# A change to a kernel

A Trainium2 kernel in raw Bass. Each change is traced through the code before it is run; then its result is given, and at the end why.

## The inputs

From the reference program:

~~~python
kernel_name = 'mk_gnn_resnorm_d4_gnn_r64_4387b3'
~~~

The reference program's inputs, by name, type and shape:

~~~text
x: float32 [100000, 32]
src: int32 [25000]
dst: int32 [25000]
edge_attr_10: float32 [25000, 10]
edge_attr_3: float32 [25000, 3]
edge_weight: float32 [25000]
L1_gnn_fc1_w1: float32 [10, 16]
L1_gnn_fc1_w2: float32 [16, 512]
L1_gnn_fc2_w1: float32 [10, 16]
L1_gnn_fc2_w2: float32 [16, 384]
L3_gnn_laplacian_lambda_max: float32 [1]
L3_gnn_cheb_W: float32 [32, 96]
L3_gnn_cheb_b: float32 [32]
L3_gnn_gat_Wsrc: float32 [32, 32]
L3_gnn_gat_bsrc: float32 [32]
L3_gnn_gat_Wdst: float32 [32, 32]
L3_gnn_gat_bdst: float32 [32]
L3_gnn_gat_attn: float32 [1, 1, 32]
L3_gnn_gat_bias: float32 [32]
~~~

## The kernel

This version passes the check below. Parts that the changes do not touch are left out, as marked.

~~~python
import concourse.bass as bass
from concourse import mybir
from contextlib import ExitStack
def gnn_resnorm_kernel(nc, x, dst_ext, src_idx, ea10_t, ea3, ew, w1cat, fc1_w2, fc2_w2, lam,
                       cheb_wt, cheb_b, wsrc_t, bsrc, wdst_t, bdst, attn, gat_bias, out):
    fp32, i32, u8 = mybir.dt.float32, mybir.dt.int32, mybir.dt.uint8
    ALU = mybir.AluOpType
    ACT = mybir.ActivationFunctionType
    AX = mybir.AxisListType.X
    N, F = x.shape
    P = 128
    K = src_idx.shape[1]
    EP = P * K
    KF = K * F
    NONE = 200000
    EPS = 1e-5
    BIG = 1e30
    NP, NR = 125, N // 125
    ND = 10
    SPANS = ((0, 4), (4, 6), (6, 8), (8, 10))
    RC = NR // ND
    GC = 7
    KG = K // GC
    T1 = 7
    N1 = K // T1
    LC = 14
    LW = KF // LC
    H = w1cat.shape[1]
    HIN = w1cat.shape[0]
    W1C, W2C = fc1_w2.shape[1], fc2_w2.shape[1]
    WC = W1C + W2C
    S3 = 3.0 ** 0.5
    L0_ROUNDS = 10
    KC = 64
    FEW_MAX = KC
    XS_FIRST = 56
    XS_FILL = -(-(K - XS_FIRST) // (L0_ROUNDS - 1))
    EC = P * KC
    KCF = KC * F
    PACK = 32768
    L1_LINKS = 13
    node_tab = nc.dram_tensor("node_tab", [N, 2], fp32).ap()
    deg_tab = nc.dram_tensor("deg_tab", [N, 1], fp32).ap()
    out_tab = nc.dram_tensor("out_tab", [N + P, F], fp32).ap()
    few_tab = nc.dram_tensor("few_tab", [EC, F], fp32).ap()
    few_pos = nc.dram_tensor("few_pos", [EP, 1], fp32).ap()
    ids_tab = nc.dram_tensor("ids_tab", [P, 4 * K], fp32).ap()
    agg_tab = nc.dram_tensor("agg_tab", [EP, F], fp32).ap()
    x3_tab = nc.dram_tensor("x3_tab", [P, KF], fp32).ap()
    ctx = ExitStack()
    with ctx:
        def sb(name, shape, dt=fp32):
            return ctx.enter_context(nc.sbuf_tensor(name, shape, dt))
        def sem(name):
            return ctx.enter_context(nc.semaphore(name))
        gates = sb("gates", [P, K, 8])
        XS, XD, G, A, B, C = (sb(n, [P, KF]) for n in ("XS", "XD", "G", "A", "B", "C"))
        mask_f = sb("mask_f", [P, KF + 4], u8)
        U = sb("U", [P, 3 * T1 * P])
# ... lines 60 to 70 left out
        ptr = sb("ptr", [P, K], i32)
        s1, s2, s3 = (sb(n, [P, K]) for n in ("s1", "s2", "s3"))
        ident = sb("ident", [P, P])
        M = sb("M", [P, P])
        MT = sb("MT", [P, P])
# ... lines 76 to 79 left out
        c_attn = sb("c_attn", [P, F])
        cols = sb("cols", [P, 8])
        cb, bs_c, bd_c, lam_c, nre, rm1, rm2, nre2 = (cols[:, i:i + 1] for i in range(8))
        dst_i = U[:, 0:K + 2].bitcast(i32)
        src_i = U[:, 200:200 + K].bitcast(i32)
        node_row = U[:, 400:400 + 2 * K].rearrange("p (k c) -> p k c", c=2)
        ids = U[:, 1024:1024 + 4 * K]
        src_g, dst_g, add_to = (U[:, 1024 + K * i:1024 + K * (i + 1)].bitcast(i32) for i in range(3))
        srcf = U[:, 1024 + 3 * K:1024 + 4 * K]
        d = U[:, 2004:2004 + K + 2]
        seg_last = U[:, 2360:2360 + K]
        spare = U[:, 2210:2211]
        bcm = U[:, 2220:2220 + P]
        RN = NR
        fp16, bf16 = mybir.dt.float16, mybir.dt.bfloat16
        iota_c = G[:, 0:400].bitcast(fp16)
        iota_p = G[:, 400:464].bitcast(fp16)
        hot_c = [G[:, 464 + 400 * u:864 + 400 * u].bitcast(bf16) for u in range(2)]
        hot_p = [G[:, 1264 + 64 * u:1328 + 64 * u].bitcast(bf16) for u in range(2)]
        stage = G[0:NP, 1392:1392 + RN]
        iota_i = G[:, 1392:1392 + RN].bitcast(i32)
        iota_q = G[:, 2192:2192 + P].bitcast(i32)
        zeros = G[:, 3792:3792 + 1024]
        node_s = G[:, 5532:5532 + 2 * K]
        blank = A[0:NP, 0:2 * RN].rearrange("p (c w) -> p c w", w=2)
        few_w, few_acc, few_row = (B[:, KCF * i:KCF * (i + 1)] for i in range(3))
        few_g, few_c0 = (C[:, KCF * i:KCF * (i + 1)] for i in range(2))
        few_mask = C[:, 2 * KCF:2 * KCF + KCF // 4].bitcast(u8)
        gt = gates[:].rearrange("p k w -> p (k w)")
        MF = gt[:, 0:P]
        (f_key, f_int, f_ptr, f_edge, f_dst, f_seg, f_deg, f_live, f_same, f_place, f_pos, f_m1, f_cs1, f_end,
         f_tmp, f_next, f_src, f_low) = (gt[:, P + KC * i:P + KC * (i + 1)] for i in range(18))
        f_one = gt[:, P + 18 * KC:P + 18 * KC + 8]
        diag = sb("diag", [P, P])
        ones = sb("ones", [P, P])
        ea = U[0:HIN, 0:T1 * P]
        hid = U[0:H, T1 * P:2 * T1 * P]
        sums = U[:, 2 * T1 * P:2 * T1 * P + 2 * T1 * 64].rearrange("p (t g w) -> p t g w", g=8, w=8)
        BD = [U[:, P * i:P * (i + 1)] for i in range(5)]
        Wa, Wb, Wc = (U[:, P * i:P * (i + 1)] for i in range(5, 8))
        w1_sb = sb("w1_sb", [HIN, 2 * H])
        in48 = sb("in48", [P, 2 * T1, 48])
        vt = sb("vt", [P, 2 * T1, 3, 8])
        w2_sb = G[0:H, KF - WC:KF]
        psW = ctx.enter_context(nc.psum_tensor("psW", [P, 2, 1024], fp32))
        psH = ctx.enter_context(nc.psum_tensor("psH", [P, 1024], fp32))
        psC = ctx.enter_context(nc.psum_tensor("psC", [P, 512], fp32))
        def bank(i):
            return psW[:, i // 2, 512 * (i % 2):512 * (i % 2) + 512]
        def row(t):
            return t[:, 0:KF].rearrange("p (k f) -> p k f", f=F)
        def row_t(t):
            return t[:, 0:KF].rearrange("p (k f) -> p f k", f=F)
        def fm(t):
            return t[:, 0:KF].rearrange("p (f k) -> p f k", k=K)
        def over_f(s):
            return s.unsqueeze(2).broadcast_to([P, s.shape[1], F])
        def over_f_fm(s):
            return s.unsqueeze(1).broadcast_to([P, F, s.shape[1]])
# ... lines 139 to 153 left out
        out_zeroed = sem("out_zeroed")
# ... lines 155 to 160 left out
        diag_ready = sem("diag_ready")
        same_done = sem("same_done")
        ids_ready = sem("ids_ready")
        ids_stored = sem("ids_stored")
        ids_back = sem("ids_back")
        equal_ready = sem("equal_ready")
        merged_mm = sem("merged_mm")
        merged_ready = sem("merged_ready")
        added = sem("added")
# ... lines 170 to 189 left out
        got = [sem(f"got{i}") for i in range(GC)]
# ... lines 191 to 246 left out
        DX = [B[0:NP, u * RC * F:(u + 1) * RC * F] for u in range(2)]
        DN = [B[0:NP, 2 * RC * F + u * RC:2 * RC * F + (u + 1) * RC] for u in range(2)]
        DS = A[0:NP, 0:RC * F]
        DQ = A[0:NP, RC * F:2 * RC * F]
        block = ctx.enter_context(nc.Block())
        @block.sync
        def _(sp):
# ... lines 254 to 259 left out
                for c, v in ((cb, cheb_b), (bs_c, bsrc), (bd_c, bdst)):
                    sp.dma_start(c[F * i:F * (i + 1), :], v.unsqueeze(1)).then_inc(s_small, 16)
            sp.wait_ge(w1_blank, 1)
            sp.dma_start(w1_sb[:, 0:H], w1cat).then_inc(s_small, 16)
            sp.dma_start(ewt[:], ew).then_inc(s_small, 16)
            sp.dma_start(r3[:], ea3).then_inc(s_small, 16)
            sp.wait_ge(blank_ready, 2)
            sp.dma_start(node_tab.rearrange("(p c) w -> p (c w)", p=NP),
                         blank.rearrange("p c w -> p (c w)")).then_inc(node_stored, 16)
            sp.wait_ge(zeros_ready, 1)
            sp.dma_start(out_tab[0:N, :].rearrange("(p a r) f -> p a (r f)", p=NP, a=25),
                         zeros[0:NP, :].unsqueeze(1).broadcast_to([NP, 25, 1024])).then_inc(out_zeroed, 16)
            sp.dma_start(out_tab[N:N + P, :], zeros[:, 0:F]).then_inc(out_zeroed, 16)
            sp.dma_start(few_pos.rearrange("(p k) o -> p (k o)", p=P), zeros[:, 0:K]).then_inc(few_zeroed, 16)
            sp.dma_start(agg_tab.rearrange("(p a r) f -> p a (r f)", p=P, a=7),
                         zeros[:, 0:KF // 7].unsqueeze(1).broadcast_to([P, 7, KF // 7])).then_inc(few_zeroed, 16)
            sp.wait_ge(stage_ready, 1)
            sp.dma_start(deg_tab.rearrange("(p c) w -> p (c w)", p=NP), stage).then_inc(deg_stored, 16)
            def store_table(r):
                sp.wait_ge(table_ready, r + 1)
                sp.dma_start(agg_v, A[:]).then_inc(table_stored, 16)
            sp.wait_ge(ids_ready, 1)
            sp.dma_start(ids_tab, ids).then_inc(ids_stored, 16)
            sp.wait_ge(mode_ready, 1)
            few = sp.value_load(flag[0:1, 0:1], min_val=0, max_val=1)
            with sp.If(few > 0):
                with sp.Fori(0, L0_ROUNDS - 1) as i:
                    sp.wait_ge(f_table, i + 1)
                    sp.dma_start(few_tab.rearrange("(p k) f -> p (k f)", p=P), few_row).then_inc(f_stored, 16)
                sp.wait_ge(f_put, 16 * KC)
                sp.dma_start(A[:], agg_v).then_inc(f_back, 16)
            with sp.Else():
                with sp.Fori(0, L0_ROUNDS - 1) as i:
                    sp.wait_ge(g_table, i + 1)
                    sp.dma_start(agg_v, A[:]).then_inc(g_stored, 16)
# ... lines 295 to 299 left out
            with sp.Fori(0, N1 - 1) as n:
                sp.wait_ge(hid_mm, n + 1)
                sp.dma_start(ea, ea10_t[:, bass.ds(n * (T1 * P) + T1 * P, T1 * P)]).then_inc(ea_in, 16)
            store_table(1)
            sp.wait_ge(wts_blank, 1)
# ... lines 305 to 312 left out
            def load_dense(t):
                u = t % 2
                sp.dma_start(DX[u], x_v[:, t, :]).then_inc(x_in[u], 16)
                sp.dma_start(DN[u], node_v[:, t, :]).then_inc(x_in[u], 16)
            def dense_span(w):
# ... lines 318 to 332 left out
                sp.dma_start(out_v[:, t1 - 1, :], DX[(t1 - 1) % 2]).then_inc(dense_stored[(t1 - 1) % 2], 16)
            sp.wait_ge(added, 16 * K)
            dense_span(0)
            sp.wait_ge(x3_ready, 1)
# ... lines 337 to 347 left out
        def _(pool):
            for j, (sm, n) in enumerate(((hist_mm, 2), (hid_ready, 1), (wts_ready, 1), (ticked, 1),
                                         (w1_used[0], 1), (w1_used[1], 1), (w2_used[0], 1), (w2_used[1], 1))):
                nc.gpsimd.memset(tick[:, j:j + 1], 0.0).then_inc(sm, n)
            nc.gpsimd.memset(blank[:, :, 0], float(NONE)).then_inc(blank_ready, 1)
            nc.gpsimd.memset(blank[:, :, 1], 0.0).then_inc(blank_ready, 1)
            nc.gpsimd.memset(ident[:], 1.0).then_inc(iota_done, 1)
            nc.gpsimd.iota(iota_i, [[1, RN]], base=0, channel_multiplier=0).then_inc(c_iota, 1)
            nc.gpsimd.iota(iota_q, [[1, P]], base=0, channel_multiplier=0).then_inc(c_iota, 1)
            nc.gpsimd.iota(node_row[:, :, 0].bitcast(i32), [[1, K]], base=0, channel_multiplier=K).then_inc(c_iota, 1)
            nc.gpsimd.iota(f_place.bitcast(i32), [[1, KC]], base=1, channel_multiplier=KC).then_inc(c_iota, 1)
            nc.gpsimd.memset(MF, 1.0).then_inc(c_far, 1)
            nc.gpsimd.iota(spare.bitcast(i32), [[1, 1]], base=N, channel_multiplier=1).then_inc(c_iota, 1)
            nc.gpsimd.memset(zeros, 0.0).then_inc(zeros_ready, 1)
            nc.gpsimd.memset(ones[:], 1.0).then_inc(iota_done, 1)
            nc.gpsimd.memset(M[:], 1.0).then_inc(iota_done, 1)
            nc.gpsimd.memset(MT[:], 1.0).then_inc(iota_done, 1)
            pool.wait_ge(iota_done, 4)
            nc.gpsimd.affine_select(ident[:], ident[:], [[-1, P]], ALU.is_equal, 0.0, base=0,
# ... lines 367 to 369 left out
            pool.wait_ge(c_far, 1)
            nc.gpsimd.affine_select(MF, MF, [[1, P]], ALU.is_gt, 0.0, base=0, channel_multiplier=-1).then_inc(c_far, 1)
            nc.gpsimd.affine_select(MT[:], MT[:], [[-1, P]], ALU.is_gt, 0.0, base=0,
                                    channel_multiplier=1).then_inc(iota_done, 1)
            def gather(dst, table, idx, bound, k, w=F):
                return nc.gpsimd.indirect_dma_start(dst[:, k * w:(k + 1) * w], None, table,
                                                    bass.IndirectOffsetOnAxis(idx[:, k:k + 1], 0),
                                                    bounds_check=bound, oob_is_err=False)
            def scatter(table, src, idx, k, w=F):
                return nc.gpsimd.indirect_dma_start(table, bass.IndirectOffsetOnAxis(idx[:, k:k + 1], 0),
                                                    src[:, k * w:(k + 1) * w], None, bounds_check=N - 1,
                                                    oob_is_err=False)
# ... lines 382 to 387 left out
            for k in range(K):
                gather(node_s, node_tab, src_g, N - 1, k, 2).then_inc(node_s_got, 16)
            for k in range(K):
                gather(XD, x, dst_g, N - 1, k).then_inc(xd_got, 16)
            for k in range(XS_FIRST):
                gather(XS, x, src_g, N - 1, k).then_inc(xs_got, 16)
            pool.wait_ge(ptr_ready, 1)
            def gather_round(r, ticks):
                pool.wait_ge(ticked, r + ticks)
                pool.wait_ge(table_stored, r * 16 + 16)
                nc.gpsimd.tensor_tensor(tick[:, 8:9], ident[:, 0:1], ident[:, 0:1], ALU.add).then_inc(ticked, 1)
                for k in range(K):
                    gather(G, agg_tab, ptr, EP - 1, k).then_inc(got[k // KG], 16)
            pool.wait_ge(mode_ready, 1)
            few = pool.value_load(flag[0:1, 0:1], min_val=0, max_val=1)
            with pool.If(few > 0):
                pool.wait_ge(few_zeroed, 32)
                pool.wait_ge(f_seg_ready, 1)
                for r in range(KC):
                    nc.gpsimd.indirect_dma_start(few_pos, bass.IndirectOffsetOnAxis(f_seg.bitcast(i32)[:, r:r + 1], 0),
                                                 f_place[:, r:r + 1], None, bounds_check=EP - 1,
                                                 oob_is_err=False).then_inc(f_seg_put, 16)
                for r in range(KC):
                    gather(few_g, x, f_src.bitcast(i32), N - 1, r).then_inc(f_x_got, 16)
                pool.wait_ge(f_seg_put, 16 * KC)
                for r in range(KC):
                    gather(f_pos, few_pos, f_ptr.bitcast(i32), EP - 1, r, 1).then_inc(f_pos_got, 16)
                pool.wait_ge(f_pos_ready, 1)
                for i in range(L0_ROUNDS - 1):
                    pool.wait_ge(f_stored, i * 16 + 16)
                    for r in range(KC):
                        gather(few_g, few_tab, f_pos.bitcast(i32), EC - 1, r).then_inc(f_got[2 * r // KC], 16)
                    for k in range(XS_FIRST + XS_FILL * i, min(K, XS_FIRST + XS_FILL * (i + 1))):
                        gather(XS, x, src_g, N - 1, k).then_inc(xs_got, 16)
                pool.wait_ge(ticked, 1)
                nc.gpsimd.memset(tick[:, 8:9], 0.0).then_inc(ticked, L0_ROUNDS - 1)
                pool.wait_ge(f_exit, 1)
                for r in range(KC):
                    nc.gpsimd.indirect_dma_start(agg_tab, bass.IndirectOffsetOnAxis(f_seg.bitcast(i32)[:, r:r + 1], 0),
                                                 few_row[:, r * F:(r + 1) * F], None, bounds_check=EP - 1,
                                                 oob_is_err=False).then_inc(f_put, 16)
                pool.wait_ge(f_put, 16 * KC)
                nc.gpsimd.memset(tick[:, 9:10], 0.0).then_inc(table_stored, 16)
            with pool.Else():
                for k in range(XS_FIRST, K):
                    gather(XS, x, src_g, N - 1, k).then_inc(xs_got, 16)
                with pool.Fori(0, L0_ROUNDS - 1) as i:
                    pool.wait_ge(ticked, i + 1)
                    pool.wait_ge(g_stored, i * 16 + 16)
                    nc.gpsimd.tensor_tensor(tick[:, 8:9], ident[:, 0:1], ident[:, 0:1], ALU.add).then_inc(ticked, 1)
                    for k in range(K):
                        gather(G, agg_tab, ptr, EP - 1, k).then_inc(g_got[k // KG], 16)
            gather_round(0, L0_ROUNDS)
            pool.wait_ge(deg_stored, 16)
            pool.wait_ge(deg_idx_ready, 2)
            for n2, idx in ((n2d, s1), (n2s, s2)):
                for k in range(K):
                    gather(n2, deg_tab, idx[:].bitcast(i32), N - 1, k, 1).then_inc(deg_got, 16)
            pool.wait_ge(table_stored, 32)
            pool.wait_ge(ids_back, 16)
            pool.wait_ge(out_zeroed, 32)
            for k in range(K):
                gather(G, agg_tab, ptr, EP - 1, k).then_inc(got[k // KG], 16)
                pool.wait_ge(merged_ready, k + 1)
                if k:
                    pool.wait_ge(added, 16 * k)
                nc.gpsimd.indirect_dma_start(out_tab, bass.IndirectOffsetOnAxis(add_to[:, k:k + 1], 0),
                                             C[:, k * F:(k + 1) * F], None, bounds_check=N + P - 1,
                                             oob_is_err=True, compute_op=ALU.add).then_inc(added, 16)
            pool.wait_ge(added, 16 * K)
            for k in range(K):
                gather(C, out_tab, dst_g, N - 1, k).then_inc(out_d_got, 16)
            pool.wait_ge(dense_go, 1)
            for k in range(K):
                gather(G, out_tab, src_g, N - 1, k).then_inc(out_s_got[k // KG], 16)
            with pool.Fori(2, 6) as r:
                gather_round(r, L0_ROUNDS - 1)
            for u in range(2):
                pool.wait_ge(dense_stored[u], 16 * (ND // 2))
            for k in range(K):
                if k % KG == 0:
                    pool.wait_ge(res_ready, k // KG + 1)
                scatter(out, A, idx_last, k).then_inc(res_stored, 16)
        @block.tensor
        def _(pe):
            pe.wait_ge(iota_done, 7)
            for t in range(2):
                pe.wait_ge(bc_ready, t + 1)
                nc.tensor.matmul(psC[:, P * t:P * (t + 1)], bcm, ident[:], start=True, stop=True).then_inc(bc_done, 1)
            def carry(q, src, matrix, width=F):
                pe.wait_ge(scan_done, q + 1)
                rhs = fm(src)[:, :, K - 1] if matrix is M else fm(src)[:, :, 0]
                nc.tensor.matmul(psC[:, 0:F], matrix[:], rhs, start=True, stop=True).then_inc(carry_done, 1)
            def carry1(q, src, lhs):
                pe.wait_ge(scan_done, q + 1)
                nc.tensor.matmul(psC[:, 0:src.shape[1]], lhs, src, start=True, stop=True).then_inc(carry_done, 1)
            carry1(0, s1[:, K - 1:K], M[:])
            carry1(1, s1[:, 0:1], MT[:])
            pe.wait_ge(zeros_ready, 1)
            zb = zeros.bitcast(bf16)
            for o, w in ((0, 512), (512, RN - 512)):
                nc.tensor.matmul(psW[:, 0, o:o + w], zb[:, 0:P], zb[:, 0:w], start=True, stop=False,
                                 skip_group_check=True)
            with pe.Fori(0, K // 2) as i:
                for u in range(2):
                    pe.wait_ge(hots_ready, i * 2 + u + 1)
                    nc.tensor.matmul(psW[:, 0, 0:512], hot_p[u][:, 0:P], hot_c[u][:, 0:512], start=False,
                                     stop=False, skip_group_check=True)
                    nc.tensor.matmul(psW[:, 0, 512:RN], hot_p[u][:, 0:P], hot_c[u][:, 512:RN], start=False,
                                     stop=False, skip_group_check=True).then_inc(hist_mm, 1)
            for o, w in ((0, 512), (512, RN - 512)):
                mm = nc.tensor.matmul(psW[:, 0, o:o + w], zb[:, 0:P], zb[:, 0:w], start=False, stop=True,
                                      skip_group_check=True)
            mm.then_inc(hist_done, 1)
            pe.wait_ge(iota_done, 7)
            with pe.Fori(0, K) as k:
                pe.wait_ge(diag_ready, k + 1)
                nc.tensor.matmul(psC[:, 0:P], ones[:], diag[:], start=True, stop=True).then_inc(same_done, 1)
            pe.wait_ge(count_ready, 1)
            nc.tensor.matmul(psC[0:1, 0:P], f_one[:, 0:1], ident[:], start=True, stop=True).then_inc(count_done, 1)
            pe.wait_ge(mode_ready, 1)
            few = pe.value_load(flag[0:1, 0:1], min_val=0, max_val=1)
            with pe.If(few > 0):
                pe.wait_ge(f_first_ready, 1)
                nc.tensor.matmul(psC[:, 0:P], bcm, ident[:], start=True, stop=True).then_inc(f_first_done, 1)
                with pe.Fori(0, L0_ROUNDS - 1) as i:
                    pe.wait_ge(f_scan, i + 1)
                    nc.tensor.matmul(psC[:, 0:F], MF, few_acc.rearrange("p (f k) -> p f k", k=KC)[:, :, KC - 1],
                                     start=True, stop=True).then_inc(f_carry, 1)
                pe.wait_ge(scan_done, 3)
                nc.tensor.matmul(psC[:, 0:F], MF, few_acc.rearrange("p (f k) -> p f k", k=KC)[:, :, KC - 1],
                                 start=True, stop=True).then_inc(carry_done, 1)
            with pe.Else():
                with pe.Fori(0, L0_ROUNDS - 1) as i:
                    pe.wait_ge(g_scan, i + 1)
                    nc.tensor.matmul(psC[:, 0:F], M[:], fm(B)[:, :, K - 1], start=True, stop=True).then_inc(g_carry, 1)
                carry(2, B, M)
            carry(3, B, MT)
            pe.wait_ge(s_small, 16 * 18)
            pe.wait_ge(s_w2, 32)
            with pe.Fori(0, N1 // 2) as i:
                for u in range(2):
                    n = i * 2 + u
                    pe.wait_ge(ea_in, i * 32 + 16 * (u + 1))
                    pe.wait_ge(hid_ready, n + 1)
                    nc.tensor.matmul(psH[0:2 * H, 0:512], w1_sb[:], ea[:, 0:512], start=True, stop=True)
                    nc.tensor.matmul(psH[0:2 * H, 512:T1 * P], w1_sb[:], ea[:, 512:T1 * P],
                                     start=True, stop=True).then_inc(hid_mm, 1)
                    pe.wait_ge(hid_ready, n + 2)
                    for j in range(2 * T1):
                        m = i * (4 * T1) + (u * 2 * T1 + j)
                        t, part = j % T1, (slice(0, W1C), slice(W1C, WC))[j // T1]
                        if (u, j) == (0, 0):
                            pe.wait_ge(wts_ready, m + 1)
                        elif (u, j) >= (0, 4):
                            pe.wait_ge(wts_ready, m - 2)
                        nc.tensor.matmul(bank((u * 2 * T1 + j) % 4)[:, 0:part.stop - part.start],
                                         hid[:, t * P:(t + 1) * P], w2_sb[:, part],
                                         start=True, stop=True).then_inc(wts_mm, 1)
            carry(4, C, M)
            carry(5, C, MT)
            with pe.Fori(0, K) as k:
                pe.wait_ge(diag_ready, k + (K + 1))
                nc.tensor.matmul(psC[:, 0:P], ones[:], diag[:], start=True, stop=True).then_inc(same_done, 1)
                pe.wait_ge(equal_ready, k + 1)
                nc.tensor.matmul(psC[:, P:P + F], B[:, 0:P], A[:, bass.ds(k * F, F)], start=True, stop=True).then_inc(merged_mm, 1)
            taken = [0]
            def linear(pairs, chunks=range(LC)):
                for c in chunks:
                    g = taken[0]
                    if g >= 4:
                        pe.wait_ge(lin_out, g - 3)
                    o = psW[:, (g // 2) % 2, 512 * (g % 2):512 * (g % 2) + LW]
                    for i, (t, w) in enumerate(pairs):
                        mm = nc.tensor.matmul(o, w, t[:, c * LW:(c + 1) * LW], start=(i == 0),
                                              stop=(i == len(pairs) - 1))
                    mm.then_inc(lin_mm, 1)
                    taken[0] += 1
# ... lines 566 to 592 left out
        def _(act):
            nstd = [0]
            def sqrt(t):
                act.wait_ge(var_ready, nstd[0] + 1)
                nc.scalar.activation(t, t, ACT.Sqrt).then_inc(std_ready, 1)
                nstd[0] += 1
            def sqrt_groups():
                for g in range(GC):
                    sqrt(s2[:, g * KG:(g + 1) * KG])
# ... lines 602 to 606 left out
            with act.Fori(0, N1 // 2) as i:
                for u in range(2):
                    n = i * 2 + u
                    W = (B, C)[u][:, 0:T1 * WC].rearrange("p (t w) -> p t w", w=WC)
                    act.wait_ge(hid_mm, n + 1)
                    nc.scalar.activation(hid, psH[0:H, 0:T1 * P], ACT.Relu, scale=float(HIN) ** -0.5).then_inc(hid_ready, 1)
                    for j in range(2 * T1):
                        m = i * (4 * T1) + (u * 2 * T1 + j)
# ... lines 615 to 626 left out
            def dense_roots(w):
                for t in range(*SPANS[w]):
                    sqrt(s1[0:NP, 0:2 * RC])
                    sqrt(s1[0:NP, 0:RC])
                    sqrt(s1[0:NP, 0:RC])
# ... lines 632 to 635 left out
            def take(dst, func, bias=None, chunks=range(LC)):
                for c in chunks:
                    g = taken[0]
                    act.wait_ge(lin_mm, g + 1)
                    o = psW[:, (g // 2) % 2, 512 * (g % 2):512 * (g % 2) + LW]
                    if bias is None:
                        nc.scalar.activation(dst[:, c * LW:(c + 1) * LW], o, func).then_inc(lin_out, 1)
                    else:
                        nc.scalar.activation(dst[:, c * LW:(c + 1) * LW], o, func, bias=bias).then_inc(lin_out, 1)
                    taken[0] += 1
# ... lines 646 to 664 left out
        def _(dve):
# ... lines 666 to 668 left out
            def link(ins):
                steps[0] += 1
                ins.then_inc(loop[2], 1)
                n = steps[0]
                dve.wait_ge(loop[2], n if loop[0] is None else loop[0] * loop[1] + n)
            nstd = [0]
            def root(ins):
                ins.then_inc(var_ready, 1)
                nstd[0] += 1
                dve.wait_ge(std_ready, nstd[0])
# ... lines 679 to 681 left out
            link(v.tensor_copy(srcf, src_i))
            v.tensor_scalar(dst_g, d[:, 1:K + 1], float(N - 1), None, ALU.min).then_inc(dst_g_ready, 1)
            v.tensor_scalar(src_g, srcf, float(N - 1), None, ALU.min).then_inc(dst_g_ready, 1)
            link(v.tensor_tensor(last[:], d[:, 1:K + 1], d[:, 2:K + 2], ALU.not_equal))
            link(v.tensor_scalar(s1[:], d[:, 1:K + 1], float(-NONE), None, ALU.add))
# ... lines 687 to 699 left out
            dve.wait_ge(iota_done, 7)
            v.tensor_copy(bcm, d[:, 1:2].broadcast_to([P, P])).then_inc(bc_ready, 1)
            dve.wait_ge(bc_done, 1)
            v.tensor_copy(bcm, d[:, K:K + 1].broadcast_to([P, P])).then_inc(bc_ready, 1)
            dve.wait_ge(bc_done, 2)
            link(v.scalar_tensor_tensor(M[:], psC[:, 0:P], d[:, K:K + 1], M[:], ALU.is_equal, ALU.mult))
            link(v.scalar_tensor_tensor(MT[:], psC[:, P:2 * P], d[:, 1:2], MT[:], ALU.is_equal, ALU.mult))
            def fix(j, m):
                dve.wait_ge(carry_done, j + 1)
                link(v.tensor_copy(cr[:, 0:1], psC[:, 0:1]))
                link(v.scalar_tensor_tensor(s1[:], m[:], cr[:, 0:1], s1[:], ALU.mult, ALU.add))
# ... lines 711 to 728 left out
            def take_carry(q):
                dve.wait_ge(carry_done, q + 1)
                link(v.tensor_copy(cr[:], psC[:, 0:F]))
            def segment_sums(q, msg, acc, res):
                v.tensor_tensor_scan(acc[:], mask_f[:, 0:KF], msg[:], 0.0, ALU.mult, ALU.add).then_inc(scan_done, 1)
                dve.wait_ge(scan_done, q + 1)
                take_carry(q)
                for f in range(F):
                    o = v.scalar_tensor_tensor(row(res)[:, :, f], m_first[:], cr[:, f:f + 1], fm(acc)[:, f, :],
                                               ALU.mult, ALU.add)
                return o
            def spread(q, msg, acc):
                v.tensor_tensor_scan(acc[:, ::-1], mask_f[:, 1:KF + 1][:, ::-1], msg[:, ::-1], 0.0,
                                     ALU.mult, ALU.add).then_inc(scan_done, 1)
                dve.wait_ge(scan_done, q + 1)
                take_carry(q)
                for f in range(F):
                    o = v.scalar_tensor_tensor(fm(acc)[:, f, :], m_last[:], cr[:, f:f + 1], fm(acc)[:, f, :],
                                               ALU.mult, ALU.add)
                link(o)
            def group(g):
                return slice(g * KG, (g + 1) * KG), slice(g * KG * F, (g + 1) * KG * F)
            def layernorm(X, Q, ks=slice(0, K)):
                x, q = row(X)[:, ks, :], row(Q)[:, ks, :]
                link(v.tensor_reduce(s1[:, ks], x, AX, ALU.add))
                link(v.tensor_scalar(s1[:, ks], s1[:, ks], -1.0 / F, None, ALU.mult))
                link(v.tensor_tensor(x, x, over_f(s1[:, ks]), ALU.add))
                link(v.tensor_tensor(q, x, x, ALU.mult))
                link(v.tensor_reduce(s2[:, ks], q, AX, ALU.add))
                root(v.tensor_scalar(s2[:, ks], s2[:, ks], 1.0 / F, EPS, ALU.mult, ALU.add))
                link(v.reciprocal(s2[:, ks], s2[:, ks]))
                return v.tensor_tensor(x, x, over_f(s2[:, ks]), ALU.mult)
            def gathered(r, c=GC - 1):
                for g in range(c + 1) if c == GC - 1 else [c]:
                    dve.wait_ge(got[g], r * (16 * KG) + 16 * KG)
            link(v.tensor_tensor(s2[:], node_row[:, :, 0], last[:], ALU.mult))
            v.tensor_tensor_scan(s1[:, ::-1], mask_f[:, 1:K + 1][:, ::-1], s2[:, ::-1], 0.0,
# ... lines 766 to 768 left out
            link(v.tensor_copy(seg_last, s1[:]))
            link(v.tensor_scalar(s3[:].bitcast(i32), srcf, 1.0 / RN, None, ALU.mult))
            link(v.tensor_copy(s2[:], s3[:].bitcast(i32)))
            link(v.scalar_tensor_tensor(s1[:], s2[:], float(-RN), srcf, ALU.mult, ALU.add))
            for test, by in ((ALU.is_lt, -1.0), (ALU.is_ge, 1.0)):
                link(v.tensor_scalar(s3[:], s1[:], 0.0 if by < 0 else float(RN), None, test))
                link(v.scalar_tensor_tensor(s2[:], s3[:], by, s2[:], ALU.mult, ALU.add))
                link(v.scalar_tensor_tensor(s1[:], s3[:], -by * RN, s1[:], ALU.mult, ALU.add))
            with dve.Fori(0, K // 2) as i:
                for u in range(2):
                    col = bass.ds(i * 2 + u, 1)
                    dve.wait_ge(hist_mm, i * 2 + u + 1)
                    v.tensor_scalar(hot_p[u][:, 0:P], iota_p[:, 0:P], s2[:, col], None, ALU.is_equal)
                    v.tensor_scalar(hot_c[u][:, 0:RN], iota_c[:, 0:RN], s1[:, col], None,
                                    ALU.is_equal).then_inc(hots_ready, 1)
            dve.wait_ge(hist_done, 1)
            v.tensor_copy(stage, psW[0:NP, 0, 0:RN]).then_inc(stage_ready, 1)
            dve.wait_ge(c_far, 2)
            base = steps[0]
            with dve.Fori(0, K) as k:
                loop[0], loop[1] = k, 1
                v.tensor_scalar(diag[:], ident[:], srcf[:, bass.ds(k, 1)], None, ALU.mult).then_inc(diag_ready, 1)
                dve.wait_ge(same_done, k + 1)
                link(v.scalar_tensor_tensor(bcm, psC[:, 0:P], srcf[:, bass.ds(k, 1)], MF, ALU.is_equal, ALU.mult,
                                            accum_out=s3[:, bass.ds(k, 1)]))
            loop[0] = None
            steps[0] = base + K
            link(v.tensor_scalar(s1[:], srcf, float(N), None, ALU.is_lt))
            link(v.scalar_tensor_tensor(s3[:], s3[:], 0.0, s1[:], ALU.is_equal, ALU.mult))
            link(v.scalar_tensor_tensor(s1[:], srcf, spare, s3[:], ALU.subtract, ALU.mult))
            v.tensor_scalar(add_to, s1[:], spare, None, ALU.add).then_inc(ids_ready, 1)
            dve.wait_ge(ids_ready, 1)
            ns = node_s.rearrange("p (k c) -> p k c", c=2)
            dve.wait_ge(node_s_got, 16 * K)
            v.tensor_copy(ptr[:], ns[:, :, 0]).then_inc(ptr_ready, 1)
            link(v.tensor_scalar(live[:], ns[:, :, 0], float(EP), None, ALU.is_lt))
            v.tensor_reduce(f_one[:, 0:1], live[:], AX, ALU.add).then_inc(count_ready, 1)
            dve.wait_ge(count_done, 1)
            link(v.tensor_reduce(f_one[0:1, 1:2], psC[0:1, 0:P], AX, ALU.max))
            v.tensor_scalar(flag[:], f_one[0:1, 1:2], float(FEW_MAX), None, ALU.is_le).then_inc(mode_ready, 1)
            dve.wait_ge(mode_ready, 1)
            root(v.tensor_scalar(n3s, ns[:, :, 1], 1.0, None, ALU.max))
            link(v.reciprocal(norms[:, 0:2, :], norms[:, 0:2, :]))
# ... lines 812 to 815 left out
            dve.wait_ge(deg_stored, 16)
            dve.wait_ge(out_zeroed, 32)
            dve.wait_ge(few_zeroed, 32)
            few = dve.value_load(flag[0:1, 0:1], min_val=0, max_val=1)
            after = steps[0]
            with dve.If(few > 0):
                steps[0], loop[2] = 0, f_step
                fi, ff = f_int.bitcast(i32), f_tmp
                def packed(value, out, out_col=None):
                    link(v.tensor_tensor(s1[:], kb, value, ALU.add))
                    link(v.tensor_tensor(s1[:], s1[:], live[:], ALU.mult))
                    top()
                    link(v.tensor_copy(fi, f_key))
                    if out_col is not None:
                        link(v.tensor_scalar(f_next.bitcast(i32), fi, 15, None, ALU.arith_shift_right))
                        link(v.tensor_copy(out_col, f_next.bitcast(i32)))
                    link(v.tensor_scalar(fi, fi, PACK - 1, None, ALU.bitwise_and))
                    link(v.tensor_copy(out, fi))
                def top():
                    for j in range(KC // 8):
                        link(v.max(f_key[:, 8 * j:8 * j + 8], s1[:]))
                        if j < KC // 8 - 1:
                            link(v.match_replace(s1[:], f_key[:, 8 * j:8 * j + 8], s1[:], 0.0))
                def index(out, value, where, shift=0.0):
                    link(v.scalar_tensor_tensor(ff, value, shift - NONE, where, ALU.add, ALU.mult))
                    link(v.tensor_scalar(out.bitcast(i32), ff, float(NONE), None, ALU.add))
# ... lines 842 to 873 left out
                dve.wait_ge(c_far, 2)
                v.tensor_copy(bcm, f_dst[:, 0:1].broadcast_to([P, P])).then_inc(f_first_ready, 1)
                dve.wait_ge(f_first_done, 1)
                link(v.scalar_tensor_tensor(MF, psC[:, 0:P], f_one[:, 2:3], MF, ALU.is_equal, ALU.mult))
# ... lines 878 to 900 left out
                def f_fm(t):
                    return t.rearrange("p (f k) -> p f k", k=KC)
                def f_rt(t):
                    return t.rearrange("p (k f) -> p f k", f=F)
# ... lines 905 to 943 left out
            with dve.Else():
# ... lines 945 to 952 left out
                PASS = 2 + 2 * GC
                with dve.Fori(0, L0_ROUNDS - 1) as i:
# ... lines 955 to 964 left out
                    for c in range(GC):
                        dve.wait_ge(g_got[c], i * (16 * KG) + 16 * KG)
                        ks = slice(c * KG, (c + 1) * KG)
                        link(v.tensor_tensor(fm(A)[:, :, ks], row_t(G)[:, :, ks], over_f_fm(cs1[:, ks]), ALU.mult))
# ... lines 969 to 997 left out
            PR = G[:, 0:T1 * 96 * 8].rearrange("p (t u w) -> p t u w", u=96, w=8)
            PF = G[:, 0:T1 * 96 * 8].rearrange("p (g u w) -> p g w u", u=16, w=8)
# ... lines 1000 to 1005 left out
            with dve.Fori(0, N1 // 2) as i:
# ... lines 1007 to 1020 left out
                for u in range(2):
                    W = (B, C)[u][:, 0:T1 * WC].rearrange("p (t w) -> p t w", w=WC)
# ... lines 1023 to 1048 left out
                for u in range(2):
                    W = (B, C)[u][:, 0:T1 * WC].rearrange("p (t w) -> p t w", w=WC)
# ... lines 1051 to 1071 left out
            loop[0] = None
            steps[0] = base + L1_LINKS * (N1 // 2)
            dve.wait_ge(deg_got, 2 * 16 * K)
            root(v.tensor_scalar(norms[:, 2:4, :], norms[:, 2:4, :], 1.0, None, ALU.add))
# ... lines 1076 to 1080 left out
            link(v.tensor_tensor(fm(B), row_t(A), over_f_fm(ewt[:]), ALU.mult))
            segment_sums(4, B, C, A).then_inc(table_ready, 1)
            dve.wait_ge(table_ready, 2)
            link(v.tensor_tensor(fm(B), row_t(A), over_f_fm(last[:]), ALU.mult))
            spread(5, B, C)
            link(v.tensor_tensor(row_t(XD), row_t(XD), fm(C), ALU.add))
            link(layernorm(XD, B))
            dve.wait_ge(ids_back, 16)
            link(v.tensor_scalar(s1[:], srcf, float(N), None, ALU.is_lt))
            link(v.tensor_tensor(s1[:], s1[:], n2d, ALU.mult))
            dve.wait_ge(table_stored, 32)
            link(v.tensor_tensor(row(A), row(XD), over_f(s1[:]), ALU.mult))
            base = steps[0]
            bcq = B[:, 0:P]
            with dve.Fori(0, K) as k:
                loop[0], loop[1] = k, 0
                v.tensor_scalar(diag[:], ident[:], srcf[:, bass.ds(k, 1)], None, ALU.mult).then_inc(diag_ready, 1)
                dve.wait_ge(same_done, k + (K + 1))
                v.tensor_scalar(bcq, psC[:, 0:P], srcf[:, bass.ds(k, 1)], None, ALU.is_equal).then_inc(equal_ready, 1)
                dve.wait_ge(merged_mm, k + 1)
                v.tensor_copy(C[:, bass.ds(k * F, F)], psC[:, P:P + F]).then_inc(merged_ready, 1)
            loop[0] = None
            gathered(1)
            link(v.tensor_tensor(row(B), row(G), over_f(live[:]), ALU.mult))
            link(v.tensor_tensor(XS[:], XS[:], B[:], ALU.add))
            link(layernorm(XS, B))
            Q = DQ.rearrange("p (r f) -> p r f", f=F)
            S = DS.rearrange("p (r f) -> p r f", f=F)
            z1, z4 = s1[0:NP, 0:RC], s1[0:NP, RC:2 * RC]
            z2, z3 = s2[0:NP, 0:RC], s3[0:NP, 0:RC]
            def wide(z):
                return z.unsqueeze(2).broadcast_to([NP, RC, F])
            def dense_span(w):
                v.tensor_copy(cr[:, 0:1], c_bias[:, 0:1]).then_inc(dense_go, 1)
                for t in range(*SPANS[w]):
                    X = DX[t % 2].rearrange("p (r f) -> p r f", f=F)
                    deg = DN[t % 2]
                    def centre():
                        link(v.tensor_reduce(z1, X, AX, ALU.add))
                        link(v.tensor_scalar(z1, z1, -1.0 / F, None, ALU.mult))
                        link(v.tensor_tensor(X, X, wide(z1), ALU.add))
                    def squares():
                        link(v.tensor_tensor(Q, X, X, ALU.mult))
                        link(v.tensor_reduce(z2, Q, AX, ALU.add))
# ... lines 1125 to 1155 left out
            def dense_out(w):
                t1 = SPANS[w][1]
                for u in range(2):
                    dve.wait_ge(dense_stored[u], 16 * ((t1 + 1 - u) // 2))
            def own_row(X, T, own, n, ks, cs):
                link(v.tensor_tensor(row(T)[:, ks, :], row(X)[:, ks, :], over_f(n[:, ks]), ALU.mult))
                link(v.tensor_tensor(T[:, cs], T[:, cs], own[:, cs], ALU.add))
                link(v.tensor_tensor(row(T)[:, ks, :], row(T)[:, ks, :], over_f(n[:, ks]), ALU.mult))
                link(v.tensor_tensor(X[:, cs], X[:, cs], T[:, cs], ALU.add))
                return layernorm(X, T, ks)
            dense_span(0)
            dense_out(0)
            dve.wait_ge(out_d_got, 16 * K)
            own_row(XD, B, C, n2d, slice(0, K), slice(0, KF)).then_inc(x3_ready, 1)
            dve.wait_ge(x3_ready, 1)
            for g in range(GC):
                ks, cs = group(g)
                dve.wait_ge(out_s_got[g], 16 * KG)
                link(own_row(XS, B, G, n2s, ks, cs))
                link(v.tensor_tensor(fm(A)[:, :, ks], row_t(XS)[:, :, ks], over_f_fm(n3s[:, ks]), ALU.mult))
# ... lines 1176 to 1263 left out
            fix(q + 2, m_last)
            v.tensor_tensor(s2[:], s3[:], s1[:], ALU.subtract).then_inc(ex_in, 1)
            dve.wait_ge(ex_out, 1)
            v.tensor_tensor_scan(s1[:], msk, s2[:], 0.0, ALU.mult, ALU.add).then_inc(scan_done, 1)
# ... lines 1268 to 1281 left out
def kernel(x, src, dst, edge_attr_10, edge_attr_3, edge_weight, L1_gnn_fc1_w1, L1_gnn_fc1_w2, L1_gnn_fc2_w1,
# ... lines 1283 to 1287 left out
    P, E = 128, src.shape[0]
    K = -(-E // P)
    pad = P * K - E
    def padded(a, value):
        a = np.asarray(a)
        return np.concatenate([a, np.full((pad,) + a.shape[1:], value, a.dtype)])
    def tiles(a, value):
        return np.ascontiguousarray(padded(a, value).reshape(P, -1))
# ... lines 1296 to 1319 left out
    aps = [nc.dram_tensor(f"in_{n}", a.shape, mybir.dt.from_np(a.dtype), kind="ExternalInput").ap()
           for n, a in arrays.items()]
    out = nc.dram_tensor("out_rows", x.shape, mybir.dt.float32, kind="ExternalOutput").ap()
# ... lines 1323 to 1326 left out
~~~

## The check

Each version is built for the chip and then run in the instruction-level simulator with its race detector on. The run must end, and the outputs must be finite and agree with the reference within bounds. A version can fail by a data race, a semaphore race, a deadlock, NaN or inf, wrong values, a read of memory that it has not written, or a refusal by the build. The simulator fills memory that was never written with NaN and refuses most reads of bytes that still belong to an earlier tile. The race detector takes semaphore waits and drains, with what follows from them, as order. Queue order serves between TensorE's matmuls and transposes, except in the row-tile case below; on another engine it does not order a compute instruction's write after an earlier compute instruction's read, whatever the distance. It also counts as data races, when nothing orders them, two engines on one PSUM bank and 32-partition quadrant, reads included; two matmuls from different row tiles of one tiling mode into one bank and quadrant; and two Pool instructions in which different Q7 cores both read or both write the same 16 partitions, the cores being counted from each operand's start partition. A wait on an engine's compute instruction covers its earlier compute instructions. Most reads of SBUF or PSUM bytes last written under another tensor's name are refused, padding included.

## Change 1, to the kernel above

~~~diff
--- before.py
+++ after.py
@@ -41,7 +41,7 @@
     L1_LINKS = 13
     node_tab = nc.dram_tensor("node_tab", [N, 2], fp32).ap()
     deg_tab = nc.dram_tensor("deg_tab", [N, 1], fp32).ap()
-    out_tab = nc.dram_tensor("out_tab", [N + P, F], fp32).ap()
+    out_tab = nc.dram_tensor("out_tab", [N + 2 * P, F], fp32).ap()
     few_tab = nc.dram_tensor("few_tab", [EC, F], fp32).ap()
     few_pos = nc.dram_tensor("few_pos", [EP, 1], fp32).ap()
     ids_tab = nc.dram_tensor("ids_tab", [P, 4 * K], fp32).ap()
@@ -89,6 +89,7 @@
         d = U[:, 2004:2004 + K + 2]
         seg_last = U[:, 2360:2360 + K]
         spare = U[:, 2210:2211]
+        spare_odd = U[:, 2212:2213]
         bcm = U[:, 2220:2220 + P]
         RN = NR
         fp16, bf16 = mybir.dt.float16, mybir.dt.bfloat16
@@ -111,6 +112,7 @@
          f_tmp, f_next, f_src, f_low) = (gt[:, P + KC * i:P + KC * (i + 1)] for i in range(18))
         f_one = gt[:, P + 18 * KC:P + 18 * KC + 8]
         diag = sb("diag", [P, P])
+        diag_odd = B[:, 512:512 + P]
         ones = sb("ones", [P, P])
         ea = U[0:HIN, 0:T1 * P]
         hid = U[0:H, T1 * P:2 * T1 * P]
@@ -269,7 +271,7 @@
             sp.wait_ge(zeros_ready, 1)
             sp.dma_start(out_tab[0:N, :].rearrange("(p a r) f -> p a (r f)", p=NP, a=25),
                          zeros[0:NP, :].unsqueeze(1).broadcast_to([NP, 25, 1024])).then_inc(out_zeroed, 16)
-            sp.dma_start(out_tab[N:N + P, :], zeros[:, 0:F]).then_inc(out_zeroed, 16)
+            sp.dma_start(out_tab[N:N + 2 * P, :].rearrange("(p r) f -> p (r f)", r=2), zeros[:, 0:2 * F]).then_inc(out_zeroed, 16)
             sp.dma_start(few_pos.rearrange("(p k) o -> p (k o)", p=P), zeros[:, 0:K]).then_inc(few_zeroed, 16)
             sp.dma_start(agg_tab.rearrange("(p a r) f -> p a (r f)", p=P, a=7),
                          zeros[:, 0:KF // 7].unsqueeze(1).broadcast_to([P, 7, KF // 7])).then_inc(few_zeroed, 16)
@@ -446,14 +448,16 @@
             pool.wait_ge(table_stored, 32)
             pool.wait_ge(ids_back, 16)
             pool.wait_ge(out_zeroed, 32)
-            for k in range(K):
-                gather(G, agg_tab, ptr, EP - 1, k).then_inc(got[k // KG], 16)
-                pool.wait_ge(merged_ready, k + 1)
+            for k in range(0, K, 2):
+                pool.wait_ge(merged_ready, k // 2 + 1)
                 if k:
                     pool.wait_ge(added, 16 * k)
-                nc.gpsimd.indirect_dma_start(out_tab, bass.IndirectOffsetOnAxis(add_to[:, k:k + 1], 0),
-                                             C[:, k * F:(k + 1) * F], None, bounds_check=N + P - 1,
-                                             oob_is_err=True, compute_op=ALU.add).then_inc(added, 16)
+                for c in (k, k + 1):
+                    nc.gpsimd.indirect_dma_start(out_tab, bass.IndirectOffsetOnAxis(add_to[:, c:c + 1], 0),
+                                                 C[:, c * F:(c + 1) * F], None, bounds_check=N + 2 * P - 1,
+                                                 oob_is_err=True, compute_op=ALU.add).then_inc(added, 16)
+                for c in (k, k + 1):
+                    gather(G, agg_tab, ptr, EP - 1, c).then_inc(got[c // KG], 16)
             pool.wait_ge(added, 16 * K)
             for k in range(K):
                 gather(C, out_tab, dst_g, N - 1, k).then_inc(out_d_got, 16)
@@ -500,9 +504,12 @@
                                       skip_group_check=True)
             mm.then_inc(hist_done, 1)
             pe.wait_ge(iota_done, 7)
-            with pe.Fori(0, K) as k:
-                pe.wait_ge(diag_ready, k + 1)
-                nc.tensor.matmul(psC[:, 0:P], ones[:], diag[:], start=True, stop=True).then_inc(same_done, 1)
+            def sources(i):
+                pe.wait_ge(diag_ready, i)
+                nc.tensor.matmul(psC[:, 0:P], ones[:], diag[:], start=True, stop=True)
+                nc.tensor.matmul(psC[:, P:2 * P], ones[:], diag_odd, start=True, stop=True).then_inc(same_done, 1)
+            with pe.Fori(0, K // 2) as i:
+                sources(i + 1)
             pe.wait_ge(count_ready, 1)
             nc.tensor.matmul(psC[0:1, 0:P], f_one[:, 0:1], ident[:], start=True, stop=True).then_inc(count_done, 1)
             pe.wait_ge(mode_ready, 1)
@@ -546,11 +553,18 @@
                                          start=True, stop=True).then_inc(wts_mm, 1)
             carry(4, C, M)
             carry(5, C, MT)
-            with pe.Fori(0, K) as k:
-                pe.wait_ge(diag_ready, k + (K + 1))
-                nc.tensor.matmul(psC[:, 0:P], ones[:], diag[:], start=True, stop=True).then_inc(same_done, 1)
-                pe.wait_ge(equal_ready, k + 1)
-                nc.tensor.matmul(psC[:, P:P + F], B[:, 0:P], A[:, bass.ds(k * F, F)], start=True, stop=True).then_inc(merged_mm, 1)
+            def merge(i):
+                pe.wait_ge(equal_ready, i + 1)
+                rows = [A[:, bass.ds(i * (2 * F) + F * u, F)] for u in range(2)]
+                nc.tensor.matmul(psH[:, 0:F], B[:, 0:P], rows[0], start=True, stop=True)
+                nc.tensor.matmul(psH[:, F:2 * F], B[:, P:2 * P], rows[0], start=True, stop=False)
+                nc.tensor.matmul(psH[:, F:2 * F], B[:, 2 * P:3 * P], rows[1], start=False,
+                                 stop=True).then_inc(merged_mm, 1)
+            sources(K // 2 + 1)
+            with pe.Fori(0, K // 2 - 1) as i:
+                merge(i)
+                sources(i + (K // 2 + 2))
+            merge(K // 2 - 1)
             taken = [0]
             def linear(pairs, chunks=range(LC)):
                 for c in chunks:
@@ -784,19 +798,34 @@
             dve.wait_ge(hist_done, 1)
             v.tensor_copy(stage, psW[0:NP, 0, 0:RN]).then_inc(stage_ready, 1)
             dve.wait_ge(c_far, 2)
+            def diagonals(i):
+                v.tensor_scalar(diag[:], ident[:], srcf[:, bass.ds(i * 2, 1)], None, ALU.mult)
+                v.tensor_scalar(diag_odd, ident[:], srcf[:, bass.ds(i * 2 + 1, 1)], None, ALU.mult).then_inc(diag_ready, 1)
+            same = [B[:, P * j:P * (j + 1)] for j in range(3)]
             base = steps[0]
-            with dve.Fori(0, K) as k:
-                loop[0], loop[1] = k, 1
-                v.tensor_scalar(diag[:], ident[:], srcf[:, bass.ds(k, 1)], None, ALU.mult).then_inc(diag_ready, 1)
-                dve.wait_ge(same_done, k + 1)
-                link(v.scalar_tensor_tensor(bcm, psC[:, 0:P], srcf[:, bass.ds(k, 1)], MF, ALU.is_equal, ALU.mult,
-                                            accum_out=s3[:, bass.ds(k, 1)]))
+            with dve.Fori(0, K // 2) as i:
+                loop[0], loop[1] = i, 1
+                diagonals(i)
+                dve.wait_ge(same_done, i + 1)
+                even, odd = bass.ds(i * 2, 1), bass.ds(i * 2 + 1, 1)
+                v.scalar_tensor_tensor(same[0], psC[:, 0:P], srcf[:, even], MF, ALU.is_equal, ALU.mult,
+                                       accum_out=s3[:, even])
+                v.scalar_tensor_tensor(same[1], psC[:, P:2 * P], srcf[:, even], ones[:], ALU.is_equal, ALU.mult,
+                                       accum_out=s2[:, even])
+                link(v.scalar_tensor_tensor(same[2], psC[:, P:2 * P], srcf[:, odd], MF, ALU.is_equal, ALU.mult,
+                                            accum_out=s3[:, odd]))
             loop[0] = None
-            steps[0] = base + K
+            steps[0] = base + K // 2
+            link(v.tensor_tensor(s3[:, 0:K:2], s3[:, 0:K:2], s2[:, 0:K:2], ALU.add))
             link(v.tensor_scalar(s1[:], srcf, float(N), None, ALU.is_lt))
             link(v.scalar_tensor_tensor(s3[:], s3[:], 0.0, s1[:], ALU.is_equal, ALU.mult))
-            link(v.scalar_tensor_tensor(s1[:], srcf, spare, s3[:], ALU.subtract, ALU.mult))
-            v.tensor_scalar(add_to, s1[:], spare, None, ALU.add).then_inc(ids_ready, 1)
+            link(v.tensor_scalar(spare_odd, spare, float(P), None, ALU.add))
+            for u, row_of in enumerate((spare, spare_odd)):
+                cols_u = slice(u, K, 2)
+                link(v.scalar_tensor_tensor(s1[:, cols_u], srcf[:, cols_u], row_of, s3[:, cols_u], ALU.subtract,
+                                            ALU.mult))
+                o = v.tensor_scalar(add_to[:, cols_u], s1[:, cols_u], row_of, None, ALU.add)
+            o.then_inc(ids_ready, 1)
             dve.wait_ge(ids_ready, 1)
             ns = node_s.rearrange("p (k c) -> p k c", c=2)
             dve.wait_ge(node_s_got, 16 * K)
@@ -1090,16 +1119,20 @@
             link(v.tensor_tensor(s1[:], s1[:], n2d, ALU.mult))
             dve.wait_ge(table_stored, 32)
             link(v.tensor_tensor(row(A), row(XD), over_f(s1[:]), ALU.mult))
-            base = steps[0]
-            bcq = B[:, 0:P]
-            with dve.Fori(0, K) as k:
-                loop[0], loop[1] = k, 0
-                v.tensor_scalar(diag[:], ident[:], srcf[:, bass.ds(k, 1)], None, ALU.mult).then_inc(diag_ready, 1)
-                dve.wait_ge(same_done, k + (K + 1))
-                v.tensor_scalar(bcq, psC[:, 0:P], srcf[:, bass.ds(k, 1)], None, ALU.is_equal).then_inc(equal_ready, 1)
-                dve.wait_ge(merged_mm, k + 1)
-                v.tensor_copy(C[:, bass.ds(k * F, F)], psC[:, P:P + F]).then_inc(merged_ready, 1)
-            loop[0] = None
+            def equal(i, more):
+                even, odd = srcf[:, bass.ds(i * 2, 1)], srcf[:, bass.ds(i * 2 + 1, 1)]
+                dve.wait_ge(same_done, i + (K // 2 + 1))
+                v.tensor_scalar(same[0], psC[:, 0:P], even, None, ALU.is_equal)
+                v.tensor_scalar(same[1], psC[:, P:2 * P], even, None, ALU.is_equal)
+                v.tensor_scalar(same[2], psC[:, P:2 * P], odd, None, ALU.is_equal).then_inc(equal_ready, 1)
+                if more:
+                    diagonals(i + 1)
+                dve.wait_ge(merged_mm, i + 1)
+                v.tensor_copy(C[:, bass.ds(i * (2 * F), 2 * F)], psH[:, 0:2 * F]).then_inc(merged_ready, 1)
+            diagonals(0)
+            with dve.Fori(0, K // 2 - 1) as i:
+                equal(i, True)
+            equal(K // 2 - 1, False)
             gathered(1)
             link(v.tensor_tensor(row(B), row(G), over_f(live[:]), ALU.mult))
             link(v.tensor_tensor(XS[:], XS[:], B[:], ALU.add))
~~~

### Trace

1. Hunks in diff order.
- `out_tab` grows from N+P to N+2P rows.
- `spare_odd = U[:, 2212:2213]` is a new view in U.
- `diag_odd = B[:, 512:512 + P]` is a new view in B.
- SP: the zeroing of the tail rows covers 2P rows, still one increment of `out_zeroed`.
- Pool: the merge loop steps by pairs, with two accumulating scatters in flight, then two gathers of G. It touches `merged_ready`, `added`, `got`, C and `add_to`.
- PE: `sources` does two matmuls into psC[:, 0:2P] per trip, K//2 trips. It touches `diag_ready` and `same_done`.
- PE: `merge` moves the product to psH[:, 0:2F], and the loop is software pipelined.
- DVE count loop: pairs, three compares into `same` (B[:, 0:3P]), with accumulator outputs to s3 and s2, then a new `add_to`.
- DVE merge loop: `equal` and `diagonals`, with one copy of 2F columns from psH to C.

2. Sizes. Zeros gives 125·25·1024 = N·F. `stage` runs 1392 to 2192, so RN = 800, N = 100000 and F = 32. The views fit K = 196: `dst_i` needs K+2 ≤ 200, `node_s` needs 5532+2K ≤ 32K, and K divides by 14. So K//2 = 98, KG = 28, KF = 6272.

3. Does `spare_odd` overlap anything? `d` spans 2004..2202, `spare` is 2210, `bcm` spans 2220..2348. Column 2212 is free. Its first write is `link(v.tensor_scalar(spare_odd, spare, float(P), ...))`, before its use as a scalar. The link closes it.

4. Tail zeroing. out_tab[N:N+256] as "(p r) f" with r=2 is [128, 64], and `zeros[:, 0:2 * F]` is [128, 64]. `out_zeroed` still reaches 32. The scatter bound N+2P-1 = 100255 matches the last spare row, N+P+127.

5. Count loop, `diag_ready`/`same_done`. Trip 0: the two diagonals are written, `diag_ready`=1; PE waits 1, writes psC[:, 0:128] and [128:256], `same_done`=1; DVE waits 1. Trip 50: both reach 51. Trip 97: both 98.
- Can PE overwrite psC while DVE reads it? `sources` of the next trip waits for `diag_ready`, raised after the previous trip's link, so the three reads are finished. No bank conflict.
- Can DVE rewrite `diag` or `diag_odd` while PE reads? The previous trip's `same_done` wait comes first. Closed.
- Two start=True matmuls in one bank clear bits only, and neither accumulates afterwards, which agrees with the Trainium skill's PSUM page.

6. Link arithmetic. loop[1]=1, one link per trip: the wait value is i+base+1, and afterwards steps = base+98. This agrees with 98 increments. It covers the two unlinked compares as earlier DVE instructions, so rewriting `same[0]` and `same[1]` is ordered.

7. Is writing s2 a write after an unordered read? The last reads of s2 are the scalars `s2[:, col]` in the histogram loop. Those tensor_scalars precede the `hots_ready` increment, PE waits up to 196, and DVE waits `hist_done`. Ordered. Only even columns of s2 are written, and only `s2[:, 0:K:2]` is read, so no stale column enters. B in this phase: the printed users (`few_w`, the scans, DX) come later. `ones` is covered by `iota_done` 7.

8. Does `add_to` name unique rows within a pair? MF keeps q > p. Odd s3 counts later odd duplicates. Even s3 counts later even duplicates, plus s2, which counts any odd column entry with the same source. So an even entry is targeted only if no odd one matches and it is the last even one; an odd entry only if it is last among odd ones. One real target per source per pair. Others go to N+p (even) or N+P+p (odd), all distinct. Pads have s1=0, hence s3=0 and a spare row. The two `add_to` writes touch disjoint columns; the increment on the last covers the first, and every column is written.

9. Are the merged values right? As lhsT, `same[1][p,q]` = (src odd of q equals src even of p), so psH[:, F:2F] for q gets the matching even rows; `same[2]` with rows[1] adds matching odd rows. Even output holds even matches only. This fits the targets of step 8. Accumulation: the start matmul on F:2F comes after the completed 0:F group; the next has start=False on set bits and adds. Nothing else writes the bank between them.

10. psH before first use. ACT's last read is the Relu of n=27; PE waits `hid_ready` ≥ 29, that is the tick's 1 plus 28 activations. Closed for the printed reader. ACT lines 615–626 are left out.

11. Merge loop, semaphore run. `diagonals(0)` raises `diag_ready` to 99; `sources(99)` sets `same_done`=99; `equal(0)` waits 0+99. Compares, `equal_ready`=1, `diagonals(1)` raises 100. PE does merge(0), `merged_mm`=1, then sources(100). DVE copies, `merged_ready`=1. Trip 50: equal waits 149, merge waits 51, sources waits 150. Trip 96: diagonals(97) raises 196, sources(196). Final: equal(97) waits 98+98-1+1 = 97+99 = 196, merge(97) waits `equal_ready` 98. No cycle.

12. Hazards there. psC: sources(i+1) waits for `diag_ready` issued after the three reads; closed. psH: merge(i+1) waits `equal_ready` i+2, raised after the copy of trip i. While PE writes psC, DVE may copy psH, in another bank. `same` is rewritten only after `merged_mm`. `diag` is rewritten after `same_done`. `diag_odd` at 512..640 is clear of 0..384. First writes to B follow the linked layernorm; A is linked before. After the loop B is overwritten after `merged_mm` 98.

13. Pool loop. k=0: waits `merged_ready` 1, scatters 0 and 1. k=2: waits `merged_ready` 2 and `added` 32, meaning both scatters fully landed. k=194: waits 98 and 3104. Then `added` reaches 3136 = 16·K, as SP and Pool wait. Two DMAs share `added`, but only their full sum is awaited, so the skill's warning on shared DMA semaphores does not bite. Accumulates on the same bytes must be ordered by the DMA page; within a pair the rows are disjoint, across pairs the wait orders them. C slices for the pair are 2F wide and written before `merged_ready`.

14. The gathers into G now come after the scatters. `got[c // KG]` still gets 28·16 more each, so `gathered(1)` waits 896 and is met. No DVE instruction waits on G earlier, so the move causes no cycle.

15. Removed names. `bcq` goes, and loop[0] stays None from the earlier reset; `equal` has no link. `base` is no longer set there; later lines are partly left out, and the printed ones do not read it.

16. Operands: strided s1, s3 and `add_to` columns on DVE, PSUM as a single tensor input, all starting at partition 0. Legal.

17. Weighing: no fault found. The riskiest access is the pair of concurrent accumulating scatters into `out_tab`; the s2 count added into even s3 and `spare_odd` make their rows disjoint, and `pool.wait_ge(added, 16 * k)` orders the pairs. The forecast is a pass.

Verdict before the run: it passes the check (chance of passing: 87 in 100).

### Result

The version passed the check.

## Why change 1 passed

A near version failed with a data race:

~~~text
PsumBankConflict: PSUM bank conflict (core 0): DVE READ(psC) and the earlier PE WRITE(psC) both use PSUM bank 6, partitions 0-31, and nothing orders them: the earlier instruction is PE instruction #1066 and engine DVE is only synchronized with PE instructions through #1064.
Prior Instruction I-11974 :  PE Matmult out=[dt.float32@psC_set+128:[[512, 128], [1, 128]]] in=[dt.float32@B_set+512:[[6272, 128], [1, 128]], dt.float32@ones_set:[[128, 128], [1, 128]]] start_tensor_calc=True stop_tensor_calc=True tile_size=(128, 128) tile_position=(0, 0)  update:S[same_done]++1
[cut]
~~~

From that version to this one:

~~~diff
--- before.py
+++ after.py
@@ -557,7 +557,7 @@
                 pe.wait_ge(equal_ready, i + 1)
                 rows = [A[:, bass.ds(i * (2 * F) + F * u, F)] for u in range(2)]
-                nc.tensor.matmul(psC[:, 2 * P:2 * P + F], B[:, 0:P], rows[0], start=True, stop=True)
-                nc.tensor.matmul(psC[:, 2 * P + F:2 * P + 2 * F], B[:, P:2 * P], rows[0], start=True, stop=False)
-                nc.tensor.matmul(psC[:, 2 * P + F:2 * P + 2 * F], B[:, 2 * P:3 * P], rows[1], start=False,
+                nc.tensor.matmul(psH[:, 0:F], B[:, 0:P], rows[0], start=True, stop=True)
+                nc.tensor.matmul(psH[:, F:2 * F], B[:, P:2 * P], rows[0], start=True, stop=False)
+                nc.tensor.matmul(psH[:, F:2 * F], B[:, 2 * P:3 * P], rows[1], start=False,
                                  stop=True).then_inc(merged_mm, 1)
             sources(K // 2 + 1)
@@ -1129,5 +1129,5 @@
                     diagonals(i + 1)
                 dve.wait_ge(merged_mm, i + 1)
-                v.tensor_copy(C[:, bass.ds(i * (2 * F), 2 * F)], psC[:, 2 * P:2 * P + 2 * F]).then_inc(merged_ready, 1)
+                v.tensor_copy(C[:, bass.ds(i * (2 * F), 2 * F)], psH[:, 0:2 * F]).then_inc(merged_ready, 1)
             diagonals(0)
             with dve.Fori(0, K // 2 - 1) as i:
~~~

The easiest place to break was the pipelined merge. After `merge(i)`, PE goes straight on to `sources(i + (K // 2 + 2))`, which writes `psC[:, 0:P]` and `psC[:, P:2 * P]`. Its only wait, on `diag_ready`, is met by `diagonals(i + 1)`, which DVE issues before it waits for `merged_mm`. So PE can write psC while DVE copies the merged rows, and nothing orders the two.

Here the product goes to `psH[:, 0:F]` and `psH[:, F:2 * F]`, and the copy reads `psH[:, 0:2 * F]`. psH is a separate tensor of 1024 fp32, two whole banks, so the overlap touches different banks. The next `merge` waits for `equal_ready`, raised by a compare that DVE runs after the copy.

The near version kept the product at `psC[:, 2 * P:2 * P + 2 * F]`. Its message names a DVE read of psC against the PE matmul into psC+128 that raises `same_done`, the second one of `sources`. The reader is that copy: no other DVE read of psC differs between the two versions. DVE was synchronized only through #1064, likely the matmul that raises `merged_mm`; the write is #1066.

The columns were disjoint. The rule that decides is one bank and quadrant, reads included; it comes from the check, the message and the Trainium skill's PSUM page, which reports such collisions as hardware errors. Neither version was run on a chip.

The trace in hindsight. The forecast was right. Step 12 decided it: "While PE writes psC, DVE may copy psH, in another bank", with `equal_ready` guarding psH. Step 17 ranked the paired scatters as the riskiest access instead; the near run shows that the bank was the closer risk.

The counts hold: the last `diag_ready` and `same_done` are 196, `added` ends at 3136, and `gathered(1)` waits for 896. K = 196 and F = 32 in step 2 were inferred; the stride 6272 of B in the message agrees.

Step 10 rested partly on the left-out ACT lines, step 7 on printed users of B only, and step 15 on left-out uses of `base`. The pass settles these for the simulator.

To carry over. When a loop is pipelined so that TensorE starts the next trip's matmuls before VectorE has copied out this trip's result, check that the two use different PSUM banks; disjoint columns of one bank do not suffice.
